# A change to a kernel

A Trainium2 kernel in raw Bass. Each change is traced through the code before it is run; then its result is given, and at the end why.

## The inputs

The reference program's inputs, by name, type and shape:

~~~text
x: float32 [1250, 512]
src: int32 [20000]
dst: int32 [20000]
L0_gnn_W: float32 [512, 512]
L0_gnn_a: float32 [1024, 1]
L0_gnn_base_w: float32 [512, 512]
L0_gnn_spline_w: float32 [512, 512, 8]
L1_gnn_W: float32 [3, 512, 512]
L1_gnn_b: float32 [3, 512]
L1_gnn_gamma: float32 [3, 512]
L1_gnn_beta: float32 [3, 512]
~~~

## The kernel

This version passes the check below. Parts that the changes do not touch are left out, as marked.

~~~python
from contextlib import ExitStack
import concourse.bass as bass
from concourse import mybir
F32 = mybir.dt.float32
F32R = mybir.dt.float32r
F16 = mybir.dt.float16
BF16 = mybir.dt.bfloat16
I32 = mybir.dt.int32
ALU = mybir.AluOpType
ACT = mybir.ActivationFunctionType
AX = mybir.AxisListType.X
P = 128
N = 1250
D = 512
E = 20000
LAYERS = 3
NT = -(-N // P)
NP = NT * P
DC = D // P
NG = 3
G = 418
NGP = NG * G
# ... lines 23 to 26 left out
KS = 5
WIN = P // FINE
STRIPS = NP // STRIP
THR = STRIPS + 2
# ... lines 31 to 42 left out
BUFS = 3
LOTS = CHUNKS // VIS
SPL = 8
KB = SPL + 1
BLK = DC * D
INV_STEP = 2.5
LEAK = 0.2
BEND = 1 - LEAK
# ... lines 51 to 54 left out
TWINS = SPL // 2
TURNS = TWINS * HALVES
# ... lines 57 to 59 left out
YB = 4
SQUARE_BLOCKS = KB
FIRST_TILES = 5
V_STATS = {1: (0, 1), 2: (2,), 5: (5, 6), 6: (7, 8)}
V_DONE = {2: (0, 3), 7: (5, 9)}
# ... lines 65 to 81 stand in the diff
DEG_AT = 256
SLOTS = 2
ERING = 3
# ... lines 85 to 90 left out
LN_TILES = ((0, 6), (6, 10))
MEAN_BANKS = (4, 5, 0)
PIECES = [(c, 0, N) for c in range(DC - 1)] + [(DC - 1, g * G, min((g + 1) * G, N)) for g in range(NG)]
VAR_BANKS = (6, 1)
SUM_BANK = (7, 4, 4)
def build(nc, x, xT, src_flat, dst_flat, WT, a_c, wk, gwT, gvec, outT):
    c16_dram = nc.dram_tensor("c16_scratch", (P, NT, NP), F16, kind="Internal").ap()
    dv_dram = nc.dram_tensor("dv_scratch", (NP,), F32, kind="Internal").ap()
    with ExitStack() as ctx:
        def sem(name):
            return ctx.enter_context(nc.semaphore(name))
        base = 16512
        used = {}
        def at(name, col, shape, dt):
            size = 1
            for s in shape:
                size *= s
            size = size * (2 if dt in (F16, BF16) else 4)
            used[name] = (col, col + -(-size // 4))
            return nc.alloc_sbuf_tensor_at(name, [P, *shape], dt, offset=base + 4 * col)
        Z1, Z2, Z3, Z4, Z5 = 0, 12800, 31232, 36352, 50432
        AT = at("AT", Z1, [SLOTS, 2, NT, HALF], F16)
        SHIFTED = at("SHIFTED", Z1 + 5120, [NP], F32)
# ... lines 114 to 133 stand in the diff
        WKh = at("WKh", Z2, [2 * KB - 2, 2, BLK // 2], F16)
        WK0 = at("WK0", Z4 + 9304, [2, 2, BLK // 2], F16)
        GWH = at("GWH", Z2, [DC, D], F32R)
        XH = at("XH", Z2 + 2048, [DC, NP], F32R)
        XL = at("XL", Z2 + 7168, [DC, NP], F32R)
        GSQ = at("GSQ", Z2 + 16384, [BLK], F16)
        GSQ1 = at("GSQ1", Z2 + 12288, [BLK], F16)
        GWf = at("GWf", Z4 + 11520, [DC, D], F32)
        GWL = at("GWL", Z2 + 16384, [DC, D], F32R)
        hx = at("hx", Z3, [NT, D], F32)
# ... lines 144 to 146 left out
        AGG = at("AGG", Z3, [DC, NGP], F32)
        Z = at("Z", Z3, [DC, NGP], F32)
        hH = at("hH", Z4, [NT, D], F16)
        hL = at("hL", Z4 + 11520, [NT, D], F16)
        OR = at("OR", Z4 + 5120, [BUFS, VIS, P], F16)
        OM = at("OM", Z4 + 8192, [BUFS, VIS, MOV], F16)
# ... lines 153 to 172 left out
        def small(name, shape, dt=F32):
            h = at(name, z5[0], shape, dt)
            z5[0] = -(-used[name][1] // 8) * 8
            return h
        ident = small("ident", [P])
        ones = small("ones", [P])
        ident16 = small("ident16", [P], F16)
        ones16 = small("ones16", [P], F16)
        iota = small("iota", [WIDE], F16)
        chunk = small("chunk", [KS])
        koff = small("koff", [STEPS])
        later = small("later", [P], F16)
        ctl = small("ctl", [1], I32)
        flag = small("flag", [4])
        acol = small("acol", [2 * DC])
        cen = small("cen", [SPL])
# ... lines 189 to 198 stand in the diff
        gpar = small("gpar", [3, LAYERS, DC])
        bnz = small("bnz", [NG, 6])
        bnm = small("bnm", [2])
        bnc = small("bnc", [4, DC])
        wsi = small("wsi", [2], I32)
        den = small("den", [NT])
        rden = small("rden", [NT])
        bex = small("bex", [NT])
# ... lines 207 to 227 left out
        LOW = at("LOW", dvb_at, [NP], F32)
# ... lines 229 to 236 left out
        bank = ctx.enter_context(nc.psum_tensor("bank", [P, 8, 512], F32))
        bank16 = bank[:, :, :].rearrange("p b c -> p (b c)").bitcast(F16).rearrange("p (b c) -> p b c", b=8)
        pads_set = sem("pads_set")
        consts_set = sem("consts_set")
# ... lines 241 to 263 left out
        rises_set = sem("rises_set")
        rises_done = sem("rises_done")
        ctl_set = sem("ctl_set")
# ... lines 267 to 276 left out
        wa_done = sem("wa_done")
        wa_set = sem("wa_set")
        wa_squared = sem("wa_squared")
        mask_set = sem("mask_set")
# ... lines 281 to 291 stand in the diff
        hi_in = [sem(f"hi_in{q}") for q in range(2 * SLOTS)]
        lo_in = [sem(f"lo_in{q}") for q in range(2 * SLOTS)]
        rows_copied = sem("rows_copied")
        bent = sem("bent")
# ... lines 296 to 312 left out
        h_rows = sem("h_rows")
        h_high = sem("h_high")
        h_low = sem("h_low")
        masked = sem("masked")
        counts_final = sem("counts_final")
        exps = sem("exps")
        att_high = sem("att_high")
        att_low = sem("att_low")
# ... lines 321 to 377 left out
        def down(col):
            return bass.AP(col.tensor, col.offset, [col.ap[0], [0, P]])
        def fours(onehot):
            return onehot.rearrange("p k (a b) -> p k a b", b=FAN)
        def ex(s):
            return EX[:, s % ERING, :]
        def mask_of(s):
            return MSK[:, s % ERING, 0:NP]
        def place(s):
            return s % (2 * SLOTS), 16 * (s // (2 * SLOTS) + 1)
        def turned(s, part):
            return AT[:, s // 2 % SLOTS, part, :, s % 2 * P:(s % 2 + 1) * P]
        def width_of(i):
            t0, t1 = GROUP_TILES[i]
            return min(t1 * P, NGP) - t0 * P
        def columns_of(i, part, j):
            t0 = GROUP_TILES[i][0]
# ... lines 395 to 400 left out
        trow = flat_bank[:, 0:NP]
# ... lines 402 to 421 left out
        def _(sp):
# ... lines 423 to 426 left out
            sp.dma_start(acol[:, :], a_c).then_inc(a_in, 16)
            sp.wait_ge(pads_set, 1)
            sp.dma_start(hx[:, 0:FIRST_TILES, :], x[0:FIRST_TILES * P, :].rearrange("(t p) d -> p t d", p=P)
                         ).then_inc(x_first, 16)
            sp.dma_start(Wt[:, :, :], WT.rearrange("(c p) d -> p c d", p=P)).then_inc(att_in, 16)
            sp.dma_start(hx[:, FIRST_TILES:NT - 1, :], x[FIRST_TILES * P:(NT - 1) * P, :].rearrange("(t p) d -> p t d", p=P)
                         ).then_inc(x_in, 16)
            sp.dma_start(hx[0:TAIL, NT - 1, :], x[(NT - 1) * P:N, :]).then_inc(x_in, 16)
            for i in range(KB):
                if i >= 2:
                    sp.wait_ge(wk_in(i - 2), wk_count(i - 2))
# ... lines 438 to 443 stand in the diff
                    sp.wait_ge(agg_unit, pair_done(s // 2 - SLOTS))
                sp.wait_ge(att_high, s + 1)
# ... lines 446 to 452 stand in the diff
            for l in range(LAYERS):
                if l > 0:
                    sp.wait_ge(gw_low, l)
                    sp.wait_ge(gw_squares, l)
                sp.dma_start(GWf[:, :, :], gwT[l].rearrange("(c p) o -> p c o", p=P)).then_inc(gw_in, 16)
                if l == 0:
                    sp.wait_ge(dvc_set, 1)
                    with nc.allow_non_contiguous_dma(reason="a column of each tile of nodes"):
                        sp.dma_start(bass.AP(dv_dram.tensor, 0, [[1, P], [P, NT]]), dvc[:, :]).then_inc(dv_out, 16)
                    sp.wait_ge(dv_out, 16)
                    sp.dma_start(dvb[:, :], bass.AP(dv_dram.tensor, 0, [[0, P], [1, NP]])).then_inc(dvb_set, 16)
                    sp.wait_ge(k_used, NG * UNITS + RING)
                    sp.wait_ge(c16_out, 16 * NT)
                    sp.dma_start(C16[:, :, :], c16_dram).then_inc(c16_in, 16)
            for i, (c, n0, n1) in enumerate(PIECES):
                sp.wait_ge(out_set, i + 1)
                sp.dma_start(outT[c * P:(c + 1) * P, n0:n1], Z[:, c, n0:n1]).then_inc(stored, 16)
            sp.wait_ge(stored, 16 * len(PIECES))
        @block.gpsimd
        def _(pool):
            nc.gpsimd.memset(hx[:, NT - 1, :], 0.0).then_inc(pads_set, 1)
# ... lines 474 to 481 left out
            nc.gpsimd.iota(koff[:, :], pattern=[[WIDE, STEPS]], base=0, channel_multiplier=0,
                           allow_small_or_imprecise_dtypes=True).then_inc(consts_set, 1)
            nc.gpsimd.memset(ident[:, :], 0.0)
            pool.drain()
            nc.gpsimd.affine_select(out=ident[:, :], in_=ident[:, :], compare_op=ALU.not_equal, fill=1.0, base=0,
# ... lines 487 to 495 stand in the diff
            def split_weights(l):
                pool.wait_ge(gw_high, l + 1)
                nc.gpsimd.tensor_tensor(GWL[:, :, :], GWf[:, :, :], GWH[:, :, :].bitcast(F32), ALU.subtract
# ... lines 499 to 503 left out
            nc.gpsimd.memset(XH[:, :, N:NP].bitcast(F32), 0.0).then_inc(xpads_zero, 1)
            pool.wait_ge(k_used, (NG - 1) * UNITS + RING + XL_FREE)
            nc.gpsimd.memset(XL[:, :, N:NP].bitcast(F32), 0.0).then_inc(xpads_zero, 1)
            pool.wait_ge(c16_in, 16)
            for t in range(NT):
                d = C16[:, t, t * P:(t + 1) * P]
                nc.gpsimd.tensor_tensor(d, d, ident16[:, :], ALU.add).then_inc(cf_set, 1)
# ... lines 511 to 514 left out
        def _(act):
# ... lines 516 to 519 left out
            nc.scalar.copy(s16[:, :, :], sT[:, :, :]).then_inc(s16_set, 1)
            def rows_fanned(i):
                k0, k1 = SLOT_SETS[i]
                act.wait_ge(split_done, i + 1)
                nc.scalar.copy(rwin[:, k0:k1, :], wide(rI[:, k0:k1], FAN)).then_inc(rwin_set, 1)
            def copy_group(n):
# ... lines 526 to 528 left out
                dst = C16[:, :, n * VIS * STRIP:(n + 1) * VIS * STRIP].rearrange("p j (b w) -> p j b w", b=2)
                nc.scalar.copy(dst, src).then_inc(sub_copied, 1)
            def statistics(t):
                if t < FIRST_TILES:
# ... lines 533 to 543 stand in the diff
                act.wait_ge(x_stats, i + 1)
                nc.scalar.activation(lnr[:, 0, t0:t1], mvx[:, t0:t1, 1:2].rearrange("p t k -> p (t k)"), ACT.Sqrt,
                                     bias=tiny[:, 1:2])
                nc.scalar.activation(lnr[:, 0, t1:t2], mv[:, 2, t1:t2], ACT.Sqrt, bias=tiny[:, 1:2], scale=1.0 / D
                                     ).then_inc(ln_rowstd, 1)
            def activations(t):
# ... lines 550 to 588 stand in the diff
            rows_fanned(1)
            for n in range(GROUPS):
# ... lines 591 to 598 left out
                    roots(0, *V_DONE[2], FIRST_TILES)
                if n == ROOTS_B:
# ... lines 601 to 623 stand in the diff
                    q, full = place(s - 2)
                    act.wait_ge(hi_in[q], full)
                nc.scalar.mul(HL[:, s % 2, 0, :], ex(s), rden[:, s:s + 1]).then_inc(att_high, 1)
            def aggregated(i, k0, k1):
                t0 = GROUP_TILES[i][0] * P
                for k in range(k0, k1):
                    act.wait_ge(agg_unit, DC * i + k + 1)
                    nc.scalar.mul(AGG[:, k, t0:t0 + width_of(i)], sums_of(i, k), 1.0 / WEIGHT_SCALE).then_inc(agg_out, 1)
            def weights_high(u):
                act.wait_ge(wscale_set, 1)
# ... lines 634 to 644 stand in the diff
                    aggregated(OUT_AFTER[s - 1], 2, DC)
                if s in OUT_AFTER:
# ... lines 647 to 649 left out
            nc.scalar.activation(mv[:, 1, 0:1], tiny[:, 0:1], ACT.Silu)
# ... lines 651 to 654 left out
            def middle(n):
# ... lines 656 to 658 left out
                nc.scalar.activation(as_half(kr[:, n % 3, :]), agg_half(g, h), ACT.Abs, bias=cen[:, j:j + 1],
                                     scale=INV_STEP).then_inc(k_far, 1)
            def nearest(n):
                act.wait_ge(k_far, n + 1)
                nc.scalar.activation(kr[:, n % 3, :], kr[:, n % 3, :], ACT.Abs, bias=cen[:, 4:5]).then_inc(k_near, 1)
# ... lines 664 to 765 left out
            def deviations(i):
                t = slice(*LN_TILES[i])
                act.wait_ge(ln_var, i + 1)
                nc.scalar.activation(rsd[:, t], bank[:, VAR_BANKS[i], 0:t.stop - t.start], ACT.Sqrt, bias=tiny[:, 1:2],
                                     scale=1.0 / D).then_inc(ln_std, 1)
# ... lines 771 to 798 left out
            for l in range(LAYERS):
# ... lines 800 to 803 left out
                if not last:
                    act.wait_ge(gw_in, 16 * (l + 2))
                    act.wait_ge(y_done, (l + 1) * NT)
                    nc.scalar.copy(GWH[:, :, :], GWf[:, :, :]).then_inc(gw_high, 1)
                    gw_squared(l + 1, GSQ1)
                for c in range(DC):
                    act.wait_ge(bn_var, l * DC + (c + 1))
                    nc.scalar.activation(bnc[:, 2, c:c + 1], bnm[:, 1:2], ACT.Sqrt, bias=tiny[:, 1:2]).then_inc(bn_std, 1)
                    act.wait_ge(bn_set, l * DC + (c + 1))
                    for k, n0, n1 in (PIECES if last else [(c, 0, NGP)]):
                        if k == c:
                            nc.scalar.activation(Z[:, c, n0:n1], Z[:, c, n0:n1], ACT.Relu, bias=bnc[:, 1, c:c + 1],
                                                 scale=bnc[:, 0, c:c + 1]).then_inc(relu_set, 1)
                    if not last:
                        act.wait_ge(relu_set, l * DC + (c + 1))
                        nc.scalar.copy(XH[:, c, 0:N], Z[:, c, 0:N]).then_inc(x_high, 1)
        @block.vector
        def _(dve):
            V = nc.vector
            V.memset(ones[:, :], 1.0)
            V.memset(ones16[:, :], 1.0)
            V.memset(later[:, :], 1.0)
# ... lines 826 to 832 stand in the diff
            dve.drain()
            V.memset(wsc[:, :], 0.0).then_inc(consts2_set, 1)
            for i, (free, n) in enumerate(((g_onehots_used, 2), (g_copied, 1), (k_used, RING),
# ... lines 836 to 842 left out
            dve.wait_ge(consts_set, 1)
            for k in range(KS):
                V.tensor_scalar(BF[:, k, :], thr[:, :], dF[:, k:k + 1], None, ALU.is_gt).then_inc(firsts_in, 1)
            V.tensor_copy(d16[:, :, :], dT[:, :, :]).then_inc(d16_set, 1)
# ... lines 847 to 877 left out
            def row_moments(t0, t1):
                dve.drain()
                for t in range(t0, t1):
                    ins = V.bn_aggr(mvx[:, t, :], bnx[:, t, :])
                ins.then_inc(x_stats, 1)
            def row_scales(i, t0, t1, t2):
# ... lines 884 to 888 left out
                V.tensor_tensor(lnr[:, 1, t1:t2], mv[:, 1, t1:t2], lnr[:, 0, t1:t2], ALU.mult).then_inc(ln_rows, 1)
            def block_squares():
                dve.wait_ge(sq_done, 1)
                V.tensor_tensor_reduce(out=JSD[:, :], in0=ident[:, :], in1=bank[:, 3, 0:P], scale=1.0, scalar=0.0,
                                       op0=ALU.mult, op1=ALU.add, accum_out=wss[:, 0:1]).then_inc(sq_read, 1)
            def order_check():
                V.tensor_tensor(drise[:, :, :], dT[:, :, 1:FINE + 1], dT[:, :, 0:FINE], ALU.subtract)
                V.tensor_tensor(rises[0:1, :], first16[0:1, 1:STRIPS + 1], first16[0:1, 0:STRIPS], ALU.subtract)
                dve.drain()
                V.tensor_scalar(flat2(jrise[:, :, :]), flat2(drise[:, :, :]), 0.0, None, ALU.is_lt, ALU.add,
                                accum_out=flag[:, 0:1])
                V.tensor_scalar(rises[0:1, :], rises[0:1, :], float(WIN - 1), None, ALU.is_gt, ALU.add,
                                accum_out=flag[0:1, 1:2]).then_inc(rises_set, 1)
            def order_flag():
                dve.wait_ge(rises_done, 1)
# ... lines 904 to 915 stand in the diff
                    dve.wait_ge(sub_counted, n - BUFS + 1)
                if n in (0, 4):
# ... lines 918 to 933 left out
                if n == SCALES_A:
                    row_scales(0, *V_DONE[2], FIRST_TILES)
# ... lines 936 to 947 stand in the diff
                V.tensor_scalar(rI[:, 0:CHUNKS], sI[:, 0:CHUNKS], P - 1, None, ALU.bitwise_and)
                V.tensor_scalar(jI[:, 0:CHUNKS], sI[:, 0:CHUNKS], 7, None, ALU.arith_shift_right)
                dve.drain()
                V.tensor_copy(rall[:, :, :], wide(rI[:, 0:CHUNKS], FAN))
                V.scalar_tensor_tensor(kall[:, :], bank[:, 6, 0:CHUNKS], float(NT), jI[:, 0:CHUNKS], ALU.mult, ALU.add)
                dve.drain()
                with dve.Fori(0, STEPS) as n:
                    dve.drain()
                    V.tensor_scalar(kcur[:, :, :], wide(kall[:, :], FAN), koff[:, bass.ds(n, 1)], None, ALU.subtract
# ... lines 957 to 966 left out
                    V.tensor_copy(C16[:, :, bass.ds(n * SUB, SUB)], bank[:, 4, 0:WIDE].rearrange("p (d j) -> p j d", j=NT)
                                  ).then_inc(g_copied, 1)
                dve.wait_ge(g_copied, 1 + STEPS)
            V.memset(junk[:, 0:1], 0.0).then_inc(counts_final, 1)
# ... lines 971 to 977 stand in the diff
                                       op0=ALU.mult, op1=ALU.max, accum_out=mx[:, 0, s:s + 1]).then_inc(masked, 1)
# ... lines 979 to 991 stand in the diff
                                       ).then_inc(att_set, 1)
                dve.wait_ge(att_set, s + 1)
                V.tensor_scalar(den[:, s:s + 1], den[:, s:s + 1], 1e-30, 1.0 / WEIGHT_SCALE, ALU.max, ALU.mult)
                dve.drain()
                V.reciprocal(rden[:, s:s + 1], den[:, s:s + 1]).then_inc(inv_set, 1)
            def attention_low(s):
# ... lines 998 to 1000 left out
                    dve.wait_ge(lo_in[q], full)
                V.scalar_tensor_tensor(HL[:, s % 2, 1, :], ex(s), rden[:, s:s + 1], HL[:, s % 2, 0, :], ALU.mult, ALU.subtract
# ... lines 1003 to 1010 stand in the diff
                dve.drain()
                V.tensor_scalar(wsi[:, 0:1], wsc[:, 1:2].bitcast(I32), 23, None, ALU.arith_shift_right)
                dve.drain()
                V.tensor_scalar(wsi[:, 1:2], wsi[:, 0:1], 125, None, ALU.subtract)
# ... lines 1015 to 1017 left out
                V.tensor_scalar(wsi[:, 1:2], wsi[:, 0:1], -1, 141, ALU.mult, ALU.add)
# ... lines 1019 to 1022 left out
            def weights_low(m):
                dve.wait_ge(wk_high, m + 1)
                V.scalar_tensor_tensor(weights(m)[:, 1, :], raw_weights(m), wsc[:, 0:1], weights(m)[:, 0, :],
                                       ALU.mult, ALU.subtract).then_inc(wk_low, 1)
# ... lines 1027 to 1031 left out
            def cube_inner(n):
                V.tensor_tensor(kb[:, n % 2, :], kr[:, n % 3, :], kb[:, n % 2, :], ALU.mult).then_inc(k_cube, 1)
# ... lines 1034 to 1042 left out
            def silu_low(g, h):
# ... lines 1044 to 1046 left out
                V.tensor_tensor(flat(slot[:, 1, :, :]), ks(i)[:, :], flat(slot[:, 0, :, :]), ALU.subtract).then_inc(k_low, 1)
            def turn_low(n):
                i = turn_item(n)
                dve.wait_ge(k_high, i + 1)
                V.tensor_tensor(kh[n % 2][:, 1, :], ks(i)[:, :], kh[n % 2][:, 0, :], ALU.subtract).then_inc(k_low, 1)
            def both(u):
                return BHL[:, u % RING, :, :, :].rearrange("p i c n -> p i (c n)")
            def upper(n):
# ... lines 1055 to 1058 left out
                mask = bass.AP(km[:, :].tensor, km[:, :].offset, [km[:, :].ap[0], [0, 2], km[:, :].ap[1]])
                V.tensor_tensor(both(u), kh[n % 2], mask, ALU.mult).then_inc(k_upper, 1)
            def lower(n):
# ... lines 1062 to 1064 left out
                V.tensor_tensor(both(u + 1), kh[n % 2], both(u), ALU.subtract).then_inc(k_lower, 1)
            def copied(g):
                dve.wait_ge(k_used, g * UNITS + (UNITS + RING))
                dve.wait_ge(xT_in, 16)
                dve.wait_ge(xpad_set, 1)
                for c in range(DC):
# ... lines 1071 to 1079 stand in the diff
            attention(1)
            attention_low(0)
            attention_low(1)
# ... lines 1083 to 1125 left out
            def input_bounds():
# ... lines 1127 to 1134 left out
                for l in range(1, LAYERS):
                    ins = V.scalar_tensor_tensor(gsx[:, l, 1:2], gxw[:, l - 1, 0:1], float(NGP), gxw[:, l - 1, 1:2],
# ... lines 1137 to 1294 left out
        def _(pe):
            mm = nc.tensor.matmul
            pe.wait_ge(consts2_set, 1)
            pe.wait_ge(firsts_in, 1)
            for k in range(KS):
                pe.wait_ge(firsts_in, k + 1)
                ins = mm(bank[:, 3, 0:THR], (later if k == 0 else ones16)[:, :], BF[:, k, :], start=(k == 0),
                         stop=(k == KS - 1))
            ins.then_inc(firsts_done, 1)
            for i, (k0, k1) in enumerate(SLOT_SETS):
                for k in range(KS):
# ... lines 1306 to 1308 left out
                    ins = mm(bank[:, (1, 3)[i], k0:k1], s16[:, k, :], Sel[:, k, k0:k1], start=(k == 0), stop=(k == KS - 1))
# ... lines 1310 to 1312 left out
                for k in range(KS):
                    ins = mm(bank[:, (0, 2)[i], k0:k1], d16[:, k, :], Sel[:, k, k0:k1], start=False, stop=(k == KS - 1))
                ins.then_inc(keys_done, 1)
            def count(n):
                for v in range(VIS):
                    out = bank[:, 4 + 2 * (n % 2) + v // PER_BANK, v % PER_BANK * MOV:(v % PER_BANK + 1) * MOV]
                    ins = mm(out, OR[:, n % BUFS, v, :], OM[:, n % BUFS, v, :], start=True, stop=True)
                ins.then_inc(sub_counted, 1)
            def vectors(d):
# ... lines 1322 to 1325 left out
                for c in range(DC):
                    ins = mm(bank[:, 2, WA_AT + 2 * d:WA_AT + 2 * d + 2], Wt[:, c, d * P:(d + 1) * P], ab[:, :, c],
                             start=(c == 0), stop=(c == DC - 1))
                if d == DC - 1:
                    ins.then_inc(wa_done, 1)
            def block_squares(i):
                pe.wait_ge(wk_in(i), wk_count(i))
                top = WKf[:, i, :].bitcast(BF16).rearrange("p (n k) -> p n k", k=2)[:, :, 1]
                for q in range(BLK // P):
                    part = top[:, q * P:(q + 1) * P]
                    ins = mm(bank[:, 3, 0:P], part, part, start=(i == 0 and q == 0),
                             stop=(i == SQUARE_BLOCKS - 1 and q == BLK // P - 1))
                if i == SQUARE_BLOCKS - 1:
                    ins.then_inc(sq_done, 1)
# ... lines 1340 to 1370 stand in the diff
                    pe.wait_ge(sub_copied, n - 1)
                count(n)
                for d in VECTORS_AT.get(n, ()):
                    vectors(d)
                if n == BOUND_AT:
                    vector_norm()
# ... lines 1377 to 1397 stand in the diff
                ins.then_inc(g_keys, 1)
                window = bank[:, 4, 0:WIDE]
                with pe.Fori(0, STEPS) as n:
                    pe.wait_ge(g_copied, n + 1)
                    mm(window, later[0:1, :], iota[0:1, :], start=True, stop=False)
                    with pe.Fori(0, LOTS // 2) as q:
                        for i in range(2):
                            pe.wait_ge(g_onehots, n * LOTS + q * 2 + (i + 1))
                            for v in range(VIS):
                                ins = mm(window, OR[:, i, v, :], OMW[:, i, v, :], start=False, stop=False)
                            ins.then_inc(g_onehots_used, 1)
                    mm(window, later[0:1, :], iota[0:1, :], start=False, stop=True).then_inc(g_counted, 1)
                pe.wait_ge(g_copied, 1 + STEPS)
            pe.wait_ge(sub_copied, GROUPS)
            pe.wait_ge(consts_set, 2)
            def degrees():
                for t in range(NT):
                    for s in range(NT):
                        ins = mm(bank[:, 3, DEG_AT + t:DEG_AT + t + 1], C16[:, s, t * P:(t + 1) * P], ones16[:, 0:1],
                                 start=(s == 0), stop=(s == NT - 1))
                ins.then_inc(degs_done, 1)
# ... lines 1419 to 1421 left out
            def attend(i, k):
                out = sums_of(i, k)
                t0, t1 = GROUP_TILES[i]
# ... lines 1425 to 1433 left out
                for j in range(NT):
                    ins = mm(out, hH[:, j, k * P:(k + 1) * P], columns_of(i, 1, j), start=False, stop=(j == NT - 1))
# ... lines 1436 to 1448 left out
            def variances(i):
                pe.wait_ge(ln_sqadded, i + 2)
                t0, t1 = LN_TILES[i]
                for t in range(t0, t1):
                    ins = mm(bank[:, VAR_BANKS[i], t - t0:t - t0 + 1], LNS[:, t * P:(t + 1) * P], ones[:, 0:1],
# ... lines 1454 to 1586 left out
~~~

## The check

Each version is built for the chip and then run in the instruction-level simulator with its race detector on. The run must end, and the outputs must be finite and agree with the reference within bounds. A version can fail by a data race, a semaphore race, a deadlock, NaN or inf, wrong values, a read of memory that it has not written, or a refusal by the build. The simulator fills memory that was never written with NaN and refuses most reads of bytes that still belong to an earlier tile. The race detector takes semaphore waits and drains, with what follows from them, as order. Queue order serves between TensorE's matmuls and transposes, except in the row-tile case below; on another engine it does not order a compute instruction's write after an earlier compute instruction's read, whatever the distance. It also counts as data races, when nothing orders them, two engines on one PSUM bank and 32-partition quadrant, reads included; two matmuls from different row tiles of one tiling mode into one bank and quadrant; and two Pool instructions in which different Q7 cores both read or both write the same 16 partitions, the cores being counted from each operand's start partition. A wait on an engine's compute instruction covers its earlier compute instructions. Most reads of SBUF or PSUM bytes last written under another tensor's name are refused, padding included.

## Change 1, to the kernel above

~~~diff
--- before.py
+++ after.py
@@ -65,17 +65,20 @@
 S_STATS = {0: 4, 6: 9}
 VECTORS_AT = {1: (0, 1), 2: (2, 3)}
 VECTORS_OUT, BOUND_AT = 3, 4
-BOUND = 1.02
+UNIT = 64.0
+SHIFT = 1480.0
 ORDER, ORDER_SUM, ORDER_FLAG = 3, 5, 6
 ROOTS_A, ROOTS_B = 2, 8
-SCALES_A, SCALES_B = 4, 10
-TURN_AT = (5, 6, 8, 9, 11, 12, 14, 15, 16, 17)
-COLS = 4
-ROW_AT, ST_AT, WA_AT, NORM_AT = 256, 384, 448, 460
-ROUND_AT = 2
+SCALES_A, SCALES_B = 4, 9
+H_AT = (5, 6, 7, 8, 9, 11, 12, 13, 14, 15)
+ROWS_IN = (11, 16, 18)
+COLS_IN = (12, 17, 18)
+H_SETS = ((0, 4), (4, 8), (8, 10))
+ST_AT, WA_AT, NORM_AT = 384, 448, 460
 GROUP_TILES = ((0, 2), (2, 4), (4, 6), (6, 8), (8, 10))
 OUT_AFTER = {3: 0, 5: 1, 7: 2}
-ROWS_AT = (11, 17)
+ROWS_AT = (13, 18)
+OWN_MASKS = 2
 SCALE_STEP, SQUARES_STEP = 6, 4
 WEIGHTS_AT = {7: 0, 8: 1}
 AGG_NEEDED = (2, 4, 5)
@@ -114,20 +117,21 @@
         OMW = at("OMW", Z1, [2, VIS, WIDE], F16)
         C16 = at("C16", Z1 + 6400, [NT, NP], F16)
         Wt = at("Wt", Z1, [DC, D], F32)
-        hT = at("hT", Z1 + 2048, [2, DC, P], F32)
-        wcol = at("wcol", Z1 + 3072, [DC, COLS], F32)
-        wjunk = at("wjunk", Z1 + 3104, [DC], F32)
-        wsum = at("wsum", Z1 + 3112, [1], F32)
-        bnx = at("bnx", Z1 + 3120, [NT, 6], F32)
-        mvx = at("mvx", Z1 + 3184, [NT, 2], F32)
-        d16 = at("d16", Z1 + 3328, [KS, P], F16)
-        s16 = at("s16", Z1 + 3648, [KS, P], F16)
-        JST = at("JST", Z1 + 4096, [2, D], F16)
+        hT = at("hT", Z1, [2, DC, NP], F16)
+        bnx = at("bnx", Z1 + 6144, [NT, 6], F32)
+        mvx = at("mvx", Z1 + 6208, [NT, 2], F32)
+        wraw = at("wraw", Z1 + 6232, [DC, 2], F32)
+        wjunk = at("wjunk", Z1 + 6240, [DC, 2], F32)
+        wsum = at("wsum", Z1 + 6248, [1], F32)
+        wunit = at("wunit", Z1 + 6256, [DC, 2], F32)
+        wsplit = at("wsplit", Z1 + 6264, [3, DC, 2], F16)
+        d16 = at("d16", Z4 + 10752, [KS, P], F16)
+        s16 = at("s16", Z4 + 11072, [KS, P], F16)
+        JST = at("JST", Z4 + 10496, [D], F16)
         BF = at("BF", Z1 + 4608, [KS, THR], F16)
         thr = at("thr", Z1 + 5416, [THR], F16)
         negs = at("negs", Z1 + 5584, [STRIPS], F16)
         first16 = at("first16", Z1 + 5744, [THR], F16)
-        strow = at("strow", Z4 + 10496, [2, P], F32)
         XT = at("XT", Z1, [DC, NGP], F32)
         LNS = at("LNS", Z1 + 5024, [NP], F32)
         WKf = at("WKf", Z2, [KB, BLK], F32)
@@ -189,10 +193,11 @@
         tiny = small("tiny", [2])
         mv = small("mv", [3, NT])
         lnr = small("lnr", [2, NT])
-        st = small("st", [NT, COLS])
+        st = small("st", [NT, 2])
+        sbend = small("sbend", [NT])
         mx = small("mx", [3, NT])
         wss = small("wss", [1])
-        bnd = small("bnd", [2])
+        bnd = small("bnd", [5])
         near = small("near", [NT])
         wsc = small("wsc", [4])
         dvc = small("dvc", [NT])
@@ -281,11 +286,11 @@
         wa_norm = sem("wa_norm")
         bound_in = sem("bound_in")
         bound_set = sem("bound_set")
-        h_turned = sem("h_turned")
-        h_cols = sem("h_cols")
-        strow_done = sem("strow_done")
-        strow_set = sem("strow_set")
-        st_done = sem("st_done")
+        hT_in = [sem(f"hT_in{b}") for b in range(len(H_SETS))]
+        wn_set = sem("wn_set")
+        rows_in = sem("rows_in")
+        cols_in = sem("cols_in")
+        sbend_set = sem("sbend_set")
         st_set = sem("st_set")
         sq_done = sem("sq_done")
         sq_read = sem("sq_read")
@@ -438,6 +443,13 @@
                 sp.dma_start(WKf[:, i, :].rearrange("p (c o) -> p c o", c=DC),
                              wk[i * D:(i + 1) * D, :].rearrange("(c p) o -> p c o", p=P)).then_inc(wk_in(i), 16)
             sp.dma_start(gpar[:, :, :, :], gvec).then_inc(gpar_in, 16)
+            sp.wait_ge(wa_done, 1)
+            for b, (t0, t1) in enumerate(H_SETS):
+                for t in range(t0, t1):
+                    sp.wait_ge(h_high, t + 1)
+                    sp.dma_start(hT[:, 0, :, t * P:(t + 1) * P], hH[:, t, :], transpose=True).then_inc(hT_in[b], 16)
+                    sp.wait_ge(h_low, t + 1)
+                    sp.dma_start(hT[:, 1, :, t * P:(t + 1) * P], hL[:, t, :], transpose=True).then_inc(hT_in[b], 16)
             for s in range(NT):
                 q, _ = place(s)
                 if s // 2 >= SLOTS:
@@ -446,7 +458,7 @@
                 sp.dma_start(turned(s, 0), HL[:, s % 2, 0, :], transpose=True).then_inc(hi_in[q], 16)
                 sp.wait_ge(att_low, s + 1)
                 sp.dma_start(turned(s, 1), HL[:, s % 2, 1, :], transpose=True).then_inc(lo_in[q], 16)
-                for t in range(2 * s, min(2 * s + 2, NT)):
+                for t in range(2 * s - 2, 2 * s) if 1 <= s <= NT // 2 else ():
                     sp.dma_start(c16_dram[:, t, :], C16[:, t, :]).then_inc(c16_out, 16)
             sp.wait_ge(agg_unit, DC * len(GROUP_TILES))
             sp.dma_start(XT[:, :, 0:N], xT.rearrange("(c p) n -> p c n", p=P)).then_inc(xT_in, 16)
@@ -487,9 +499,6 @@
                                     pattern=[[-1, P]], channel_multiplier=1)
             pool.drain()
             nc.gpsimd.tensor_copy(ident16[:, :], ident[:, :]).then_inc(consts_set, 1)
-            for t in range(NT):
-                pool.wait_ge(h_high, t + 1)
-                nc.gpsimd.tensor_tensor(hL[:, t, :], hx[:, t, :], hH[:, t, :], ALU.subtract).then_inc(h_low, 1)
             pool.wait_ge(agg_unit, DC * len(GROUP_TILES))
             nc.gpsimd.memset(XT[:, :, N:NGP], 0.0).then_inc(xpad_set, 1)
             nc.gpsimd.memset(LNS[:, NGP:NP], 0.0).then_inc(xpad_set, 1)
@@ -533,11 +542,11 @@
                     act.wait_ge(x_first, 16)
                 else:
                     act.wait_ge(x_in, 32)
-                nc.scalar.activation(JST[:, 0, :], hx[:, t, :], ACT.Identity, accum_out=mv[:, 0, t:t + 1])
+                nc.scalar.activation(JST[:, :], hx[:, t, :], ACT.Identity, accum_out=mv[:, 0, t:t + 1])
                 act.drain()
                 nc.scalar.mul(mv[:, 1, t:t + 1], mv[:, 0, t:t + 1], -1.0 / D)
                 act.drain()
-                nc.scalar.activation(JST[:, 1, :], hx[:, t, :], ACT.Square, bias=mv[:, 1, t:t + 1],
+                nc.scalar.activation(JST[:, :], hx[:, t, :], ACT.Square, bias=mv[:, 1, t:t + 1],
                                      accum_out=mv[:, 2, t:t + 1])
                 act.drain()
             def roots(i, t0, t1, t2):
@@ -550,39 +559,30 @@
                 act.wait_ge(ln_rows, 1 if t < FIRST_TILES else 2)
                 nc.scalar.activation(hx[:, t, :], hx[:, t, :], ACT.Relu, bias=lnr[:, 1, t:t + 1],
                                      scale=lnr[:, 0, t:t + 1]).then_inc(h_rows, 1)
-            def turned(t):
-                act.wait_ge(h_turned, t + 1)
-                if t >= 2:
-                    act.wait_ge(strow_done, t - 1)
-                nc.scalar.copy(hT[:, t % 2, :, :], bank[:, 3, :]).then_inc(h_cols, 1)
-            def dots(t):
-                act.wait_ge(strow_done, t + 1)
-                if t >= 2:
-                    act.wait_ge(st_done, t - 1)
-                nc.scalar.copy(strow[0:COLS, t % 2, :], bank[0:COLS, 2, ROW_AT:ROW_AT + P]).then_inc(strow_set, 1)
+            def rounded(t):
+                act.wait_ge(h_rows, t + 1)
+                nc.scalar.copy(hH[:, t, :], hx[:, t, :]).then_inc(h_high, 1)
             def columns_out():
-                act.wait_ge(st_done, NT)
-                nc.scalar.copy(st[:, :, :].rearrange("p t k -> p (t k)"), bank[:, 2, ST_AT:ST_AT + NT * COLS]
+                act.wait_ge(cols_in, len(H_SETS))
+                nc.scalar.copy(st[:, :, :].rearrange("p t k -> p (t k)"), bank[:, 2, ST_AT:ST_AT + NT * 2]
                                ).then_inc(st_set, 1)
             def vectors():
                 act.wait_ge(wa_done, 1)
                 both = bank[:, 2, WA_AT:WA_AT + 2 * DC].rearrange("p (c k) -> p c k", k=2)
-                nc.scalar.copy(wcol[:, :, 0:2], both)
-                nc.scalar.mul(wcol[:, :, 2:3], both[:, :, 0:1], BEND)
-                nc.scalar.mul(wcol[:, :, 3:4], both[:, :, 0:1], -BEND).then_inc(wa_set, 1)
-                act.wait_ge(wa_set, 1)
-                nc.scalar.activation(wjunk[:, :], wcol[:, :, 1:2].rearrange("p c k -> p (c k)"), ACT.Square,
-                                     accum_out=wsum[:, 0:1]).then_inc(wa_squared, 1)
+                nc.scalar.copy(wraw[:, :, :], both).then_inc(wa_set, 1)
+                nc.scalar.activation(wjunk[:, :, :].rearrange("p c k -> p (c k)"), bank[:, 2, WA_AT:WA_AT + 2 * DC],
+                                     ACT.Square, accum_out=wsum[:, 0:1]).then_inc(wa_squared, 1)
             def vector_bound():
                 act.wait_ge(wa_norm, 1)
                 nc.scalar.activation(bnd[:, 0:1], bank[:, 2, NORM_AT:NORM_AT + 1], ACT.Sqrt, bias=tiny[:, 0:1],
-                                     scale=BOUND * D).then_inc(bound_in, 1)
+                                     scale=1.0 / (UNIT * UNIT)).then_inc(bound_in, 1)
             def rows_low(b):
                 c0, c1 = b * 512, min((b + 1) * 512, NP)
-                act.wait_ge(st_done, c1 // P)
+                act.wait_ge(rows_in, b + 1)
+                if b == 2:
+                    act.wait_ge(cols_in, len(H_SETS))
                 act.wait_ge(rises_set, 1)
-                act.wait_ge(bound_in, 1)
-                nc.scalar.activation(SHIFTED[:, c0:c1], trow[:, c0:c1], ACT.Identity, bias=bnd[:, 0:1])
+                nc.scalar.activation(SHIFTED[:, c0:c1], trow[:, c0:c1], ACT.Identity, bias=cen[:, 7:8])
                 nc.scalar.mul(LOW[:, c0:c1], trow[:, c0:c1], LEAK).then_inc(rows_copied, 1)
             rows_fanned(0)
             statistics(3)
@@ -601,23 +601,18 @@
                     roots(1, *V_DONE[7], NT)
                     nc.scalar.activation(mv[:, 0, 0:1], tiny[:, 0:1], ACT.Exp)
                 for t in range(NT):
-                    if n == TURN_AT[t]:
-                        turned(t)
-                for t in range(NT):
-                    if n == TURN_AT[t] + 1:
-                        dots(t)
-                for t in range(NT):
-                    if n == TURN_AT[t] - 1:
+                    if n == H_AT[t]:
                         activations(t)
+                        rounded(t)
                 for b in range(2):
                     if n == ROWS_AT[b]:
                         rows_low(b)
+            rows_low(2)
             columns_out()
-            rows_low(2)
             def exponential(s):
                 act.wait_ge(bent, s + 1)
                 act.wait_ge(exp_bias, s + 1)
-                nc.scalar.activation(ex(s), ex(s), ACT.Exp, bias=bex[:, s:s + 1]).then_inc(exps, 1)
+                nc.scalar.activation(ex(s), ex(s), ACT.Exp, bias=bex[:, s:s + 1], scale=bnd[:, 0:1]).then_inc(exps, 1)
             def weight_high(s):
                 act.wait_ge(inv_set, s + 1)
                 if s >= 2:
@@ -634,11 +629,20 @@
                 if u >= 2:
                     act.wait_ge(wk_low, u - 1)
                 nc.scalar.mul(weights(u)[:, 0, :], raw_weights(u), wsc[:, 0:1]).then_inc(wk_high, 1)
+            def mask(s):
+                act.wait_ge(counts_final, 1)
+                act.wait_ge(mask_set, s)
+                if s >= ERING:
+                    act.wait_ge(att_low, s - ERING + 1)
+                nc.scalar.activation(mask_of(s), C16[:, s, :], ACT.Sign).then_inc(mask_set, 1)
             exponential(0)
             exponential(1)
+            mask(2)
             weight_high(0)
             for s in range(1, NT):
                 weight_high(s)
+                if s + 2 < NT:
+                    mask(s + 2)
                 if s + 1 < NT:
                     exponential(s + 1)
                 if s - 1 in OUT_AFTER:
@@ -826,7 +830,7 @@
             V.memset(flag[:, :], 0.0)
             dve.drain()
             V.memset(later[0:1, :], 0.0)
-            for k, v in enumerate([1.5 - j for j in range(TWINS)] + [-2.0, 2.0, 1.0]):
+            for k, v in enumerate([1.5 - j for j in range(TWINS)] + [-2.0, 2.0, 1.0, SHIFT]):
                 V.memset(cen[:, k:k + 1], v)
             V.memset(tiny[:, 0:1], 1e-30)
             V.memset(tiny[:, 1:2], EPS)
@@ -904,12 +908,23 @@
                 V.tensor_tensor(flag[0:1, 2:3], bank[0:1, 0, 0:1], flag[0:1, 1:2], ALU.add)
                 dve.drain()
                 V.tensor_copy(ctl[0:1, :], flag[0:1, 2:3]).then_inc(ctl_set, 1)
-            def rounded(t):
-                dve.wait_ge(h_rows, t + 1)
-                V.tensor_copy(hH[:, t, :], hx[:, t, :]).then_inc(h_high, 1)
+            def low_half(t):
+                dve.wait_ge(h_high, t + 1)
+                V.tensor_tensor(hL[:, t, :], hx[:, t, :], hH[:, t, :], ALU.subtract).then_inc(h_low, 1)
             def bounds():
                 dve.wait_ge(bound_in, 1)
-                V.tensor_scalar(bnd[:, 1:2], bnd[:, 0:1], LEAK, None, ALU.mult).then_inc(bound_set, 1)
+                V.reciprocal(bnd[:, 1:2], bnd[:, 0:1])
+                V.tensor_scalar(bnd[:, 2:3], bnd[:, 0:1], -1.0, None, ALU.mult)
+                V.tensor_scalar(bnd[:, 3:4], bnd[:, 0:1], -LEAK, None, ALU.mult)
+                V.tensor_scalar(bnd[:, 4:5], bnd[:, 0:1], LEAK * SHIFT, None, ALU.mult)
+                V.memset(wsplit[:, 2, :, :], 0.0)
+                dve.wait_ge(wa_set, 1)
+                dve.drain()
+                V.tensor_scalar(wunit[:, :, :], wraw[:, :, :], bnd[:, 1:2], None, ALU.mult)
+                dve.drain()
+                V.tensor_copy(wsplit[:, 0, :, :], wunit[:, :, :])
+                dve.drain()
+                V.tensor_tensor(wsplit[:, 1, :, :], wunit[:, :, :], wsplit[:, 0, :, :], ALU.subtract).then_inc(wn_set, 1)
             split(0)
             for n in range(GROUPS):
                 if n >= BUFS:
@@ -936,12 +951,13 @@
                 if n == SCALES_B:
                     row_scales(1, *V_DONE[7], NT)
                 for t in range(NT):
-                    if n == TURN_AT[t] + ROUND_AT:
-                        rounded(t)
+                    if n == H_AT[t] + 1:
+                        low_half(t)
             dve.wait_ge(ctl_set, 1)
             bad = dve.value_load(ctl[0:1, 0:1], min_val=0, max_val=1 << 20)
             with dve.If(bad > 0):
                 dve.wait_ge(sub_copied, GROUPS)
+                dve.wait_ge(cols_in, len(H_SETS))
                 dve.wait_ge(g_keys, 1)
                 V.tensor_copy(sI[:, 0:CHUNKS], bank[:, 6, CHUNKS:2 * CHUNKS])
                 dve.drain()
@@ -971,7 +987,8 @@
             def largest(s):
                 if s >= ERING:
                     dve.wait_ge(att_low, s - ERING + 1)
-                V.tensor_scalar(mask_of(s), C16[:, s, :], 1.0, None, ALU.min).then_inc(mask_set, 1)
+                if s < OWN_MASKS:
+                    V.tensor_scalar(mask_of(s), C16[:, s, :], 1.0, None, ALU.min).then_inc(mask_set, 1)
                 dve.wait_ge(rows_copied, 3)
                 dve.wait_ge(mask_set, s + 1)
                 V.tensor_tensor_reduce(out=mask_of(s), in0=mask_of(s), in1=SHIFTED[:, :], scale=1.0, scalar=0.0,
@@ -979,13 +996,13 @@
             def bias_column(s):
                 t = slice(s, s + 1)
                 dve.wait_ge(masked, s + 1)
-                V.scalar_tensor_tensor(mx[:, 1, t], mx[:, 0, t], -1.0, near[:, t], ALU.mult, ALU.add)
-                V.scalar_tensor_tensor(mx[:, 2, t], mx[:, 0, t], -LEAK, bnd[:, 1:2], ALU.mult, ALU.add)
+                V.scalar_tensor_tensor(mx[:, 1, t], mx[:, 0, t], bnd[:, 2:3], near[:, t], ALU.mult, ALU.add)
+                V.scalar_tensor_tensor(mx[:, 2, t], mx[:, 0, t], bnd[:, 3:4], bnd[:, 4:5], ALU.mult, ALU.add)
                 dve.drain()
                 V.tensor_tensor(bex[:, t], mx[:, 1, t], mx[:, 2, t], ALU.min).then_inc(exp_bias, 1)
             def bent_row(s):
                 dve.wait_ge(masked, s + 1)
-                V.scalar_tensor_tensor(ex(s), trow, st[:, s, 2:3], LOW[:, :], ALU.add, ALU.max).then_inc(bent, 1)
+                V.scalar_tensor_tensor(ex(s), trow, sbend[:, s:s + 1], LOW[:, :], ALU.add, ALU.max).then_inc(bent, 1)
             def attention(s):
                 dve.wait_ge(exps, s + 1)
                 V.scalar_tensor_tensor(ex(s), ex(s), 2.0, C16[:, s, :], ALU.min, ALU.mult, accum_out=den[:, s:s + 1]
@@ -1003,8 +1020,6 @@
                                        ).then_inc(att_low, 1)
             dve.wait_ge(sub_counted, GROUPS)
             dve.wait_ge(sub_copied, GROUPS)
-            dve.wait_ge(st_done, NT)
-            dve.wait_ge(st_set, 1)
             def weight_scale():
                 dve.wait_ge(sumsq_done, 1)
                 V.tensor_scalar(wsc[:, 1:2], bank[:, 3, 0:1], 1e-30, None, ALU.add)
@@ -1071,9 +1086,19 @@
                     xc = XT[:, c, g * G:(g + 1) * G]
                     ins = V.scalar_tensor_tensor(xc, bank[:, 4 * (g % 2) + c, 0:G], wsc[:, 1:2], xc, ALU.mult, ALU.add)
                 ins.then_inc(kan_copied, 1)
-            V.tensor_scalar(near[:, :], st[:, :, 3:4].rearrange("p t k -> p (t k)"), bnd[:, 0:1], None, ALU.add)
+            def source_columns():
+                dve.wait_ge(st_set, 1)
+                V.tensor_tensor(sbend[:, :], st[:, :, 0:1].rearrange("p t k -> p (t k)"),
+                                st[:, :, 1:2].rearrange("p t k -> p (t k)"), ALU.add)
+                dve.drain()
+                V.tensor_scalar(sbend[:, :], sbend[:, :], BEND, None, ALU.mult)
+                dve.drain()
+                V.tensor_scalar(near[:, :], sbend[:, :], SHIFT, bnd[:, 2:3], ALU.subtract, ALU.mult).then_inc(sbend_set, 1)
+                dve.wait_ge(sbend_set, 1)
             for s in range(2):
                 largest(s)
+                if s == 0:
+                    source_columns()
                 bent_row(s)
                 bias_column(s)
             attention(0)
@@ -1340,31 +1365,23 @@
             def vector_norm():
                 pe.wait_ge(wa_squared, 1)
                 mm(bank[:, 2, NORM_AT:NORM_AT + 1], ones[:, :], wsum[:, 0:1], start=True, stop=True).then_inc(wa_norm, 1)
-            def turn(t):
-                pe.wait_ge(h_rows, t + 1)
-                pe.wait_ge(consts_set, 2)
-                if t >= 1:
-                    pe.wait_ge(h_cols, t)
+            def rows(b):
+                t0, t1 = H_SETS[b]
+                pe.wait_ge(hT_in[b], 32 * (t1 - t0))
+                pe.wait_ge(wn_set, 1)
                 for c in range(DC):
-                    ins = nc.tensor.transpose(bank[:, 3, c * P:(c + 1) * P], hx[:, t, c * P:(c + 1) * P], ident[:, :])
-                ins.then_inc(h_turned, 1)
-            def dots(t):
-                pe.wait_ge(h_cols, t + 1)
-                pe.wait_ge(wa_set, 1)
-                if t >= 1:
-                    pe.wait_ge(strow_set, t)
-                else:
-                    pe.wait_ge(bound_in, 1)
-                for c in range(DC):
-                    ins = mm(bank[0:COLS, 2, ROW_AT:ROW_AT + P], wcol[:, c, :], hT[:, t % 2, c, :], start=(c == 0),
-                             stop=(c == DC - 1))
-                ins.then_inc(strow_done, 1)
-            def row_spread(t):
-                pe.wait_ge(strow_set, t + 1)
-                row = strow[0:COLS, t % 2, :]
-                mm(bank[:, 2, ST_AT + t * COLS:ST_AT + (t + 1) * COLS], row, ident[0:COLS, 0:COLS], start=True, stop=True)
-                mm(bank[:, t // 4, t % 4 * P:(t % 4 + 1) * P], down(ident[0:COLS, 1:2]), row, start=True, stop=True
-                   ).then_inc(st_done, 1)
+                    for i, k in ((0, 0), (1, 0), (0, 1)):
+                        ins = mm(trow[:, t0 * P:t1 * P], down(wsplit[:, i, c, 1:2]), hT[:, k, c, t0 * P:t1 * P],
+                                 start=(c == 0 and i + k == 0), stop=(c == DC - 1 and k == 1))
+                ins.then_inc(rows_in, 1)
+            def cols(b):
+                for t in range(*H_SETS[b]):
+                    for c in range(DC):
+                        for k in range(2):
+                            ins = mm(bank[:, 2, ST_AT + 2 * t:ST_AT + 2 * t + 2], hT[:, k, c, t * P:(t + 1) * P],
+                                     wsplit[:, 0:2 + k:1 + k, c, 0], start=(c == 0 and k == 0),
+                                     stop=(c == DC - 1 and k == 1))
+                ins.then_inc(cols_in, 1)
             for n in range(GROUPS):
                 pe.wait_ge(onehots, n + 1)
                 if n >= 2:
@@ -1377,21 +1394,17 @@
                 if n == ORDER_SUM:
                     pe.wait_ge(rises_set, 1)
                     mm(bank[0:1, 0, 0:1], ones[:, 0:1], flag[:, 0:1], start=True, stop=True).then_inc(rises_done, 1)
-                if n == TURN_AT[0] + 2:
-                    pe.wait_ge(ctl_set, 1)
-                for t in range(NT):
-                    if n == TURN_AT[t] + 2:
-                        row_spread(t)
-                for t in range(NT):
-                    if n == TURN_AT[t]:
-                        turn(t)
-                for t in range(NT):
-                    if n == TURN_AT[t] + 1:
-                        dots(t)
+                for b in range(len(H_SETS)):
+                    if n == ROWS_IN[b]:
+                        pe.wait_ge(ctl_set, 1)
+                        rows(b)
+                    if n == COLS_IN[b]:
+                        cols(b)
             pe.wait_ge(ctl_set, 1)
             bad = pe.value_load(ctl[0:1, 0:1], min_val=0, max_val=1 << 20)
             with pe.If(bad > 0):
                 pe.wait_ge(sub_copied, GROUPS)
+                pe.wait_ge(consts_set, 2)
                 for k in range(KS):
                     for c0, part in ((k * FINE, d16), (CHUNKS + k * FINE, s16)):
                         ins = mm(bank[:, 6, c0:c0 + FINE], part[:, k, :], ident16[:, 0:P:WIN], start=True, stop=True)
~~~

### Trace

1. The diff, in order.
 - Constants: `UNIT`, `SHIFT`, `H_AT`, `ROWS_IN`, `COLS_IN`, `H_SETS`, `OWN_MASKS`.
 - Zone 1: `hT` becomes f16 at Z1; `bnx`..`wsplit` move to Z1+6144 and up. `d16`, `s16` and `JST` move to Z4+10496 and up.
 - Small tensors: `st` shrinks, `sbend` is new, `bnd` has 5 columns.
 - Semaphores: `hT_in`, `wn_set`, `rows_in`, `cols_in`, `sbend_set`.
 - SP: DMA transposes of `hH`/`hL`; `C16` stores come one turn later.
 - Pool: loses the `hL` loop.
 - ACT: rounds `hH`, rescales, writes masks from 2 on, swaps `columns_out` and `rows_low(2)`.
 - DVE: `low_half`, `bounds`, `source_columns`, new bias algebra.
 - PE: `rows` and `cols` replace transposes and dots.

2. Zone 1 extents, in columns of 4 bytes.
 - `hT` is 2·4·1280 f16 = 5120. `SHIFTED` is 5120–6400, so `wsplit` (6264–6276), `wraw` and `mvx` lie under its last third.
 - Could `SHIFTED` destroy `wsplit` before PE finishes? `rows_low(b)` writes 5120–5632, 5632–6144 and 6144–6400. Only b=2 touches these, and it has `act.wait_ge(cols_in, len(H_SETS))`.
 - `mvx` readers are covered by `ln_rows`; `wraw` and `wunit` by `wn_set`, then `rows_in`. Ordered.

3. `hT` over `Wt` (0–2048) and `BF` (from 4608): SP does `sp.wait_ge(wa_done, 1)`. PE reads `BF` for `firsts_done` before `vectors`, and a wait on PE covers earlier PE work. `AT` overwrites `hT` only after `att_high`, which ACT raises after `columns_out`. `OMW` in the fallback has the new `dve.wait_ge(cols_in, ...)`. All close.

4. `JST` is 10496–10752, `d16` 10752–11072, `s16` 11072–11392; `hL` starts at 11520. `WK0` reaches 11352, but `weights_high` runs at s=7, long after the fallback's PE reads, which precede attention through `g_copied`. The single `JST` is written twice per tile, with `act.drain()` between and after. Other Z4 names are in left-out lines and cannot be tested.

5. Transposes: `hT[:, 0, :, t*P:(t+1)*P]` is [128,4,128] from [128,512] f16, the same form as `turned`. All are issued from SP, one stream, so the Trainium skill's corruption of two transposing streams does not arise. Set 0 has 4 tiles × 2 × 16 = 128 = `32*(t1-t0)`; set 2 has 64. The waits are for full totals, so no partial count can satisfy them.

6. Liveness in the group loop.
 - PE n=11 `rows(0)` needs tile 3: ACT at n=8, DVE at n=9. DVE's wait is `sub_counted` 7, already met.
 - `rows(1)` at 16 needs tile 7: ACT 13, DVE 14 (`sub_counted` 12). ACT at 13 takes `activations(7)` before `rows_low(0)`, which needs `rows_in` 1 from PE n=11.
 - `rows(2)` at 18 needs tile 9: ACT 15, DVE 16.
 - Tile 5 at ACT 11 needs `ln_rows` 2: roots at 8, scales at 9. No cycle here.

7. PSUM.
 - `rows(0)`/`rows(1)` fill banks 0 and 1; `rows(2)` is bank 2 columns 0–256; `cols` uses 384–404 of bank 2.
 - Could a `start` clear an open group? `rows` finishes its 12 matmuls before the next group; each tile's `cols` group of 8 is consecutive. As the Trainium skill's PSUM page has it, `first_mm` clears bits and leaves data, so finished sums stay.
 - Bank 0's order sum is read by DVE before `ctl_set`, which PE awaits. Bank 2's norm is read before `bound_in`, behind `wn_set`.

8. Swapped outputs: after `rows_copied` reaches 3, ACT still reads bank 2 in `columns_out` while DVE may start. Do they meet? `largest(0)` reads only `SHIFTED` and the mask. `source_columns` has `dve.wait_ge(st_set, 1)` before `bent_row(0)` reads `trow`. That line replaces the removed early wait.

9. Numbers.
 - `bnd0` = ‖w‖/64, so `wunit` has norm 64. A normalised row has norm at most √512 ≈ 22.63, so |dot| ≤ 1448 < 1480 and the shifted values stay positive.
 - `wsplit[:, 0:2+k:1+k, c, 0]` gives parts 0,1 for k=0 and 0,2 for k=1; part 2 is zeroed. Column sums are hi·hi + lo·hi + hi·lo.
 - `near` = −b·sbend + b·SHIFT; `mx1` = −b(max+SHIFT) + near = −b(max+sbend). `mx2` = −0.2·b·max. The minimum is −b times the largest score that `bent_row` forms. `scale=bnd[:,0:1]` restores units.
 - `cen` has 4+4 = 8 entries, its size, and `cen[:, 7:8]` is SHIFT.

10. `bounds`: `wsplit` 0 and 1 have drains between dependent steps, and `wn_set` sits on the last instruction, covering the memset. `near`, `sbend` and `bnd` are drained or awaited. ACT's own `bnd0` is visible through `bound_in`, DVE, then `exp_bias`.

11. Masks: DVE raises `mask_set` to 1, 2; ACT's `mask(s)` waits for s, then raises it to s+1. Two engines increment, yet each increment follows the previous value, so no wait is ambiguous. Slot reuse: `att_low` ≥ s−2 follows `largest(s-3)` on DVE. `C16` is ready: DVE passed `sub_copied` GROUPS before mask 1, and `counts_final` covers the fallback. Sign of a count is 0 or 1.

12. Could masks deadlock? `mask(2)` needs only `counts_final` 1 and `mask_set` 2. `mask(3)` follows `weight_high(1)` and needs `att_low` 1, from `attention_low(0)`, which needs only `att_high` 1. `mask(4)` needs `att_low` 2 and stands after `weight_high(2)`. DVE's later order is left out; the printed opening fits, with masks two steps ahead of use.

13. Removed waits. PE's `consts_set, 2` left with `turn`; it is re-added in the fallback and stands after the loop. Bank 3 squares shared that bank with the old transposes. DVE's `ident` read sits behind `sq_done`, whose call site is left out. Pool's `hL` work moves to DVE with `h_high` awaited. ACT's earlier `hH` write at n=5 follows `ln_rows` 1, raised by DVE at n=4.

14. `C16` stores: s=1..5 give t = 0..9, ten stores, matching `16 * NT`.

15. Weighing: no printed line yields a fault. The riskiest new access is ACT's write of `SHIFTED` 6144–6400 over `wsplit`, closed by the `cols_in` wait; next is the mask hand-over, closed by `mask_set`. Left-out Z4 names and DVE order leave some doubt. The forecast is a pass.

Verdict before the run: it passes the check (chance of passing: 75 in 100).

### Result

The version passed the check. It also gave the right result on a Trainium2 chip.

## Why change 1 passed

A near version failed with a data race:

~~~text
PsumBankConflict: PSUM bank conflict (core 0): Activation READ(bank) and the earlier PE WRITE(bank) both use PSUM bank 2, partitions 0-31, and nothing orders them: the earlier instruction is PE instruction #481 and engine Activation is only synchronized with PE instructions through #465.
Prior Instruction I-3307 :  PE Matmult out=[dt.float32@bank_set+1426:[[4096, 128], [1, 2]]] in=[dt.float16@wsplit_61_set+6:[[24, 128], [16, 2]], dt.float16@hT_54_set+10112:[[10240, 128], [1, 128]]] start_tensor_calc=False stop_tensor_calc=True tile_size=(128, 128) tile_position=(0, 0)  update:S[cols_in]++1
[cut]
~~~

From that version to this one:

~~~diff
--- before.py
+++ after.py
@@ -73,5 +73,5 @@
 H_AT = (5, 6, 7, 8, 9, 11, 12, 13, 14, 15)
 ROWS_IN = (11, 16, 18)
-COLS_IN = (12, 17, 19)
+COLS_IN = (12, 17, 18)
 H_SETS = ((0, 4), (4, 8), (8, 10))
 ST_AT, WA_AT, NORM_AT = 384, 448, 460
@@ -459,5 +459,5 @@
                 sp.wait_ge(att_low, s + 1)
                 sp.dma_start(turned(s, 1), HL[:, s % 2, 1, :], transpose=True).then_inc(lo_in[q], 16)
-                for t in range(2 * s, min(2 * s + 2, NT)):
+                for t in range(2 * s - 2, 2 * s) if 1 <= s <= NT // 2 else ():
                     sp.dma_start(c16_dram[:, t, :], C16[:, t, :]).then_inc(c16_out, 16)
             sp.wait_ge(agg_unit, DC * len(GROUP_TILES))
@@ -580,4 +580,6 @@
                 c0, c1 = b * 512, min((b + 1) * 512, NP)
                 act.wait_ge(rows_in, b + 1)
+                if b == 2:
+                    act.wait_ge(cols_in, len(H_SETS))
                 act.wait_ge(rises_set, 1)
                 nc.scalar.activation(SHIFTED[:, c0:c1], trow[:, c0:c1], ACT.Identity, bias=cen[:, 7:8])
@@ -1403,4 +1405,5 @@
             with pe.If(bad > 0):
                 pe.wait_ge(sub_copied, GROUPS)
+                pe.wait_ge(consts_set, 2)
                 for k in range(KS):
                     for c0, part in ((k * FINE, d16), (CHUNKS + k * FINE, s16)):
~~~

The place most easily broken is bank 2. `rows(2)` leaves the last 256 columns of `trow` there, and `cols` writes columns 384–404 of the same bank. ACT's `rows_low(2)` reads `trow` from it, so it must not overlap `cols(2)`. A line that keeps this is `act.wait_ge(cols_in, len(H_SETS))` under `if b == 2`. `rows_in` alone does not cover `cols(2)`, which PE issues after `rows(2)`.

In the near version that wait was missing and `COLS_IN` ended in 19. The message names PE's write at bank+1426, which is 1024 + 402: tile 9's pair, in the matmul that raises `cols_in`. `cols(2)` holds 2 × 4 × 2 = 16 matmuls, and 481 − 16 = 465, so ACT was ordered only up to the instruction before them. The ACT reader is not named; likely it is `rows_low(2)`, since `columns_out` waits for `cols_in`. The two edits were not run separately. With 18, `cols(2)` stands before the counts of the next group, and ACT may already be ordered behind those through `sub_counted`, so the earlier `COLS_IN` may also close the race without the wait. The other two edits, to the `C16` stores and to `consts_set`, do not touch bank 2.

The deciding rule, two engines on one bank and quadrant, reads included, stands in the check, the message and the Trainium skill's PSUM page. The same wait also orders `SHIFTED`'s write after PE's reads of `wsplit`.

The trace in hindsight. The forecast was right. Step 2 decided it: it quoted the `cols_in` wait, though for the overlap of `SHIFTED` with `wsplit`. Step 7 treated bank 2 without asking whether ACT's read of `trow` meets `cols(2)`; that is the hazard the near version hit, so the reason was partly reached. No step's conclusion is false, but step 8 says that `largest(0)` reads only `SHIFTED` and the mask, while it also reads `C16` to make that mask; `C16` is in SBUF, so the answer about bank 2 stands. Step 4 (other Z4 names), step 12 (DVE's later order) and step 13 (call site of `block_squares`) rested on left-out lines; the passing run settles them for the simulator on the paths that it executed, and the chip's right result was reported separately.

To carry over. When matmul outputs of two kinds share a PSUM bank and 32-partition quadrant, check that each reader on another engine is ordered against every write there, earlier or later, and not only against those to the columns it reads.
